# A change to a kernel

A Trainium2 kernel in Tile. Each change is traced through the code before it is run; then its result is given, and at the end why.

## The kernel

This version passes the check below. Parts that the changes do not touch are left out, as marked.

~~~python
from contextlib import ExitStack
import numpy as np
import concourse.bass as bass
import concourse.tile as tile
from concourse import mybir
from concourse._compat import with_exitstack
from concourse.masks import make_identity
F32 = mybir.dt.float32
BF16 = mybir.dt.bfloat16
I32 = mybir.dt.int32
U32 = mybir.dt.uint32
AF = mybir.ActivationFunctionType
ALU = mybir.AluOpType
AX = mybir.AxisListType
# ... lines 15 to 17 left out
P = 128
D = 256
KC = D // P
SEG = 512
TT = SEG // P
E = 64
F = 64
TOPK = 4
EPS = 1e-5
H = 16
# ... lines 28 to 33 stand in the diff
    shape = list(a.shape)
    shape[axis] = n
    return a.to_broadcast(shape)
def track(steps, lo, hi):
    return [(lo + (hi - lo) * n / len(steps), step) for n, step in enumerate(steps)]
def merge(*tracks):
    for _, step in sorted((s for t in tracks for s in t), key=lambda s: s[0]):
        step()
@with_exitstack
def hybrid_kernel(ctx: ExitStack, tc: tile.TileContext, a: dict, out: bass.AP):
    nc = tc.nc
    B, T, _ = a["x"].shape
    N = B * T
    NSEG = N // SEG
    SPB = T // SEG
    NS = a["swd"].shape[0] // P
    NPAGE = (N * TOPK + E * (P - 1)) // P
    NPAIR = (NPAGE + 1) // 2
    def seg_dram(t, i):
        b, s = divmod(i, SPB)
        return t[b, s * SEG : (s + 1) * SEG, :].rearrange("(t p) d -> p t d", p=P)
    const = ctx.enter_context(tc.tile_pool(name="const", bufs=1))
    dram = ctx.enter_context(tc.tile_pool(name="dram", bufs=1, space=DRAM))
    psum = ctx.enter_context(tc.tile_pool(name="psum", bufs=3, space=PSUM))
    def bank(tag, name, shape=None):
        return psum.tile(shape or [P, SEG], F32, tag=tag, bufs=2 if tag == "C" else 3, name=name)
    ident = const.tile([P, P], F32, name="ident")
    make_identity(nc, ident)
    eps_t = const.tile([P, 1], F32, name="eps_t")
    nc.vector.memset(eps_t, EPS)
    xs = [const.tile([P, TT, D], F32, name=f"x{i}") for i in range(NSEG)]
    nc.sync.dma_start(out=xs[0], in_=seg_dram(a["x"], 0))
    ones = const.tile([P, P], BF16, name="ones")
    nc.vector.memset(ones, 1.0)
    upper = const.tile([P, P], BF16, name="upper")
    nc.gpsimd.affine_select(
        out=upper, in_=ones, compare_op=ALU.is_ge, fill=0.0, base=-1,
        pattern=[[1, P]], channel_multiplier=-1,
    )
    experts_i = const.tile([P, E], I32, name="experts_i")
    nc.gpsimd.iota(experts_i, pattern=[[1, E]], base=0, channel_multiplier=0)
    experts = const.tile([P, E], F32, name="experts")
# ... lines 76 to 81 stand in the diff
    nc.vector.tensor_copy(out=pages, in_=pages_i)
    wr_sb = const.tile([P, KC, E], F32, name="wr_sb")
    rbias = const.tile([P, E], F32, name="rbias")
    WD = KC * 2 * F
    wx = dram.tile([E, P, WD + P], F32, name="wx")
    sent = dram.tile([NPAIR * P, 2, D], F32, name="sent")
    made = dram.tile([NPAIR * P, 2, D], F32, name="made")
    rows_sent = sent.rearrange("r j d -> (r j) d")
# ... lines 90 to 95 stand in the diff
    def load_router():
        nc.sync.dma_start(out=wr_sb, in_=a["router_w"].rearrange("(k p) f -> p k f", p=P))
        nc.sync.dma_start(out=rbias, in_=a["router_bias"].partition_broadcast(P))
    def load_shared(what):
        got = []
        for n, w in enumerate(("swg", "swu", "swd")):
            t = wide(n, f"{what}{w}").rearrange("p (k f) -> p k f", f=a[w].shape[1])
            nc.sync.dma_start(out=t, in_=a[w].rearrange("(k p) f -> p k f", p=P))
            got.append(t)
        return got
    def clear_pages(zeros, lo, hi):
        nc.sync.dma_start(
            out=sent[lo * P : hi * P].rearrange("(c p) j d -> p c (j d)", p=P),
            in_=bc(zeros, 1, hi - lo),
        )
    def lay_out_experts():
        for k in range(KC):
            for j, w in enumerate((a["wg"], a["wu"])):
                c = (k * 2 + j) * F
                nc.sync.dma_start(
                    out=wx[:, :, c : c + F],
                    in_=w[k * P : (k + 1) * P, :].rearrange("p (e f) -> e p f", f=F),
                )
        for h in range(2):
            nc.sync.dma_start(
                out=wx[:, h * F : (h + 1) * F, WD:],
                in_=a["wd"][:, h * P : (h + 1) * P].rearrange("(e f) d -> e f d", f=F),
# ... lines 123 to 129 stand in the diff
            st = pool.tile([P, 6], F32, tag="ln_st", name=f"st_{i}_{t}")
            nc.vector.bn_stats(out=st, in_=xt)
            nc.vector.bn_aggr(out=mv[:, t, :], in_=st)
# ... lines 133 to 144 stand in the diff
        for k in range(KC):
            tp = bank("B", f"tp_{i}_{k}", [P, n * P])
            for t in range(n):
                nc.tensor.transpose(
                    tp[:, t * P : (t + 1) * P], xn[:, t, k * P : (k + 1) * P], ident
                )
            nc.any.tensor_copy(out=xnT[:, k, :], in_=tp)
    class Ffn:
# ... lines 153 to 160 stand in the diff
            def norm():
                st["xn"] = layernorm(pool, [xs[i][:, t, :] for t in range(TT)], nm)
                self.xnT[i] = self.turned(i)
                transposed(st["xn"], TT, self.xnT[i], nm)
            def logits():
                xnT = self.xnT[i]
                lp = bank("B", f"lp_{nm}", [P, TT, E])
                for t in range(TT):
                    for k in range(KC):
                        nc.tensor.matmul(
                            lp[:, t, :], lhsT=xnT[:, k, t * P : (t + 1) * P], rhs=wr_sb[:, k, :],
                            start=(k == 0), stop=(k == KC - 1),
                        )
                lg = pool.tile([P, TT, E], F32, tag="lg", name=f"lg_{nm}")
                nc.scalar.copy(out=lg, in_=lp)
                st["lg"] = lg
            def pick():
                lg = st["lg"]
                sel = pool.tile([P, TT, E], F32, tag="sel", name=f"sel_{nm}")
                nc.vector.tensor_add(out=sel, in0=lg, in1=bc(rbias, 1, TT))
                m8 = pool.tile([P, TT, 8], F32, tag="m8", name=f"m8_{nm}")
                ix = pool.tile([P, TT, 8], U32, tag="ix", name=f"ix_{nm}")
                for t in range(TT):
                    nc.vector.max(out=m8[:, t, :], in_=sel[:, t, :])
                    nc.vector.max_index(out=ix[:, t, :], in_max=m8[:, t, :], in_values=sel[:, t, :])
                ixf = pool.tile([P, TT, TOPK], F32, tag="ixf", name=f"ixf_{nm}")
                nc.vector.tensor_copy(out=ixf, in_=ix[:, :, :TOPK])
                oh = pool.tile([P, TT, TOPK, E], BF16, tag="oh", bufs=1, name=f"oh_{nm}")
                nc.vector.tensor_tensor(
                    out=oh.rearrange("p t k e -> p (t k) e"), in0=bc(experts, 1, TT * TOPK),
                    in1=bc(ixf.rearrange("p t k -> p (t k)"), 2, E), op=ALU.is_equal,
                )
# ... lines 193 to 264 stand in the diff
                nc.vector.tensor_mul(out=tmp, in0=oh, in1=bc(v, 2, TOPK))
                got = self.keep.tile([P, TT * TOPK], F32, tag=what, name=f"{what}_{nm}")
                nc.vector.tensor_reduce(
                    out=got, in_=tmp.rearrange("p t k e -> p (t k) e"), axis=AX.X, op=ALU.add
                )
                return got
            def weigh():
                row = of_picked(st["oh"], st["pos"], "row")
                to, sl, pg = (
                    self.keep.tile([P, TT * TOPK], U32, tag=n, bufs=b, name=f"{n}_{nm}")
                    for n, b in (("to", None), ("to_sl", 2), ("to_pg", 2))
                )
                nc.vector.tensor_copy(out=to, in_=row)
                nc.vector.tensor_scalar(
                    out=sl, in0=to, scalar1=P - 1, scalar2=1,
                    op0=ALU.bitwise_and, op1=ALU.logical_shift_left,
                )
                nc.vector.tensor_scalar(
                    out=pg, in0=to, scalar1=P.bit_length() - 1, scalar2=1,
                    op0=ALU.logical_shift_right, op1=ALU.bitwise_and,
                )
                nc.vector.tensor_scalar(
                    out=to, in0=to, scalar1=P.bit_length(), scalar2=P.bit_length(),
                    op0=ALU.logical_shift_right, op1=ALU.logical_shift_left,
                )
                nc.vector.tensor_tensor(out=to, in0=to, in1=sl, op=ALU.bitwise_or)
                nc.vector.tensor_tensor(out=to, in0=to, in1=pg, op=ALU.bitwise_or)
                st["to"] = to
                w = of_picked(st["oh"], st["lg"], "w")
                wv = w.rearrange("p (t k) -> p t k", k=TOPK)
                mx = pool.tile([P, TT], F32, tag="mx", name=f"mx_{nm}")
                nc.vector.tensor_reduce(out=mx, in_=wv, axis=AX.X, op=ALU.max)
                nc.vector.tensor_sub(out=wv, in0=wv, in1=bc(mx, 2, TOPK))
                nc.scalar.activation(out=w, in_=w, func=AF.Exp)
                sm = pool.tile([P, TT], F32, tag="sm", name=f"sm_{nm}")
                nc.vector.tensor_reduce(out=sm, in_=wv, axis=AX.X, op=ALU.add)
                nc.vector.reciprocal(out=sm, in_=sm)
                nc.vector.tensor_mul(out=wv, in0=wv, in1=bc(sm, 2, TOPK))
                self.pick[i] = dict(to=to, w=w)
            def send(t):
                for k in range(TOPK):
                    c = t * TOPK + k
                    ins = nc.gpsimd.indirect_dma_start(
                        out=rows_sent[: pairs_until(i) * 2 * P, :],
                        out_offset=bass.IndirectOffsetOnAxis(ap=st["to"][:, c : c + 1], axis=0),
                        in_=st["xn"][:, t, :], in_offset=None,
                    )
                    group = f"sends_{self.name}"
                    tc.declare_no_dep(
# ... lines 314 to 320 stand in the diff
            def up(c):
                if c == 0:
                    st["h"] = self.pool.tile([P, NS, SEG], F32, tag="sh", bufs=1, name=f"sh_{nm}")
                s = slice(c * P, (c + 1) * P)
                g, u = bank("A", f"g_{nm}_{c}"), bank("A", f"u_{nm}_{c}")
                for ps, w in ((g, self.weights[0]), (u, self.weights[1])):
                    for k in range(KC):
                        nc.tensor.matmul(
                            ps, lhsT=w[:, k, s], rhs=self.xnT[i][:, k, :],
                            start=(k == 0), stop=(k == KC - 1),
                        )
                h = st["h"][:, c, :]
                nc.scalar.activation(out=h, in_=g, func=AF.Silu)
                nc.vector.tensor_mul(out=h, in0=u, in1=h)
            def down(q):
                o = bank("C", f"o_{nm}_{q}", [P, 2, D])
                for t in range(2):
                    s = slice((2 * q + t) * P, (2 * q + t + 1) * P)
                    for c in range(NS):
                        nc.tensor.matmul(
                            o[:, t, :], lhsT=st["h"][:, c, s], rhs=self.weights[2][:, c, :],
                            start=(c == 0), stop=(c == NS - 1),
                        )
                xt = xs[i][:, 2 * q : 2 * q + 2, :]
                nc.vector.tensor_add(out=xt, in0=o, in1=xt)
            return [lambda c=c: up(c) for c in range(NS)] + [
# ... lines 347 to 354 stand in the diff
                nm = f"{self.name}{p}"
                _, got = nc.values_load_multi_w_load_instructions(
                    self.owner[p : p + 1, :], engines=[SP], min_val=0, max_val=E - 1,
                    skip_runtime_bounds_check_because="place() counts at most E - 1 experts",
                )
                x = pool.tile([P, 2, D], F32, tag="rx", bufs=4, name=f"rx_{nm}")
                w = pool.tile([P, 4, D], F32, tag="R4", bufs=4, name=f"rw_{nm}")
                w = w.rearrange("p a d -> p (a d)")[:, : 2 * (WD + P)].rearrange("p (j c) -> p j c", j=2)
                nc.sync.dma_start(out=x, in_=sent[p * P : (p + 1) * P])
                for j, e in enumerate(got):
# ... lines 365 to 367 left out
                st[p] = dict(x=x, w=w)
            def up(p):
                nm, s = f"{self.name}{p}", st[p]
                tp = bank("B", f"rt_{nm}", [P, KC, 2, P])
# ... lines 372 to 376 left out
                xT = pool.tile([P, KC, 2, P], F32, tag="rxT", bufs=2, name=f"rxT_{nm}")
                nc.vector.tensor_copy(out=xT, in_=tp)
                s["xT"] = xT
            def mid(p):
                nm, s = f"{self.name}{p}", st[p]
                gu = bank("A", f"rg_{nm}", [P, 2, P])
# ... lines 383 to 388 left out
                act = pool.tile([P, 2, P], F32, tag="rs", bufs=2, name=f"rs_{nm}")
                nc.scalar.activation(out=act[F:], in_=gu[:F], func=AF.Silu)
                h = pool.tile([P, 2, P], F32, tag="rh", bufs=2, name=f"rh_{nm}")
# ... lines 392 to 394 left out
            def down(p):
                nm, s = f"{self.name}{p}", st.pop(p)
                y = pool.tile([P, 2, D], F32, tag="ry", bufs=2, name=f"ry_{nm}")
                for c in range(2):
                    r = slice(c * F, (c + 1) * F)
                    yp = bank("B", f"rp_{nm}_{c}", [P, 2, P])
# ... lines 401 to 408 left out
            def step(p):
                if p < NPAIR:
                    load(p)
                for d, f in ((2, up), (3, mid), (4, down)):
                    if 0 <= p - d < NPAIR:
                        f(p - d)
# ... lines 415 to 420 stand in the diff
                for k in range(TOPK):
# ... lines 422 to 428 stand in the diff
            def add(t):
                for k in range(TOPK):
                    c = t * TOPK + k
                    nc.vector.scalar_tensor_tensor(
                        out=xs[i][:, t, :], in0=got[t][:, k, :], scalar=s["w"][:, c : c + 1],
                        in1=xs[i][:, t, :], op0=ALU.mult, op1=ALU.add,
# ... lines 435 to 446 stand in the diff
        rvk = pa.tile([P, KC, 3 * D], F32, name="rvk")
        wout = pa.tile([P, KC, D], F32, name="wout")
        w_t = pa.tile([P, KC], F32, name="w_t")
        u_t = pa.tile([P, KC], F32, name="u_t")
        nc.sync.dma_start(out=rvk, in_=a["W_rvk"].rearrange("(k p) d -> p k d", p=P))
        nc.sync.dma_start(out=w_t, in_=a["time_decay"])
        nc.sync.dma_start(out=u_t, in_=a["time_first"])
        nc.sync.dma_start(out=wout, in_=a["W_out"].rearrange("(k p) d -> p k d", p=P))
        load_router()
        ffn.weights = load_shared("f1_")
        nc.sync.dma_start(out=xs[1], in_=seg_dram(a["x"], 1))
        zeros = pa.tile([P, 2 * D], F32, name="zeros")
        nc.vector.memset(zeros, 0.0)
        done = 0
        for i in range(NSEG):
            if i > 1:
# ... lines 463 to 479 stand in the diff
                        ps, lhsT=rvk[:, k, lo : lo + P], rhs=st["xnT"][:, k, :],
# ... lines 481 to 549 stand in the diff
                op = bank("B", f"op_{i}_{h}", [P, 2, D])
                for t in range(2):
                    c0 = (2 * h + t) * P
                    for hf in range(KC):
                        nc.tensor.matmul(
                            op[:, t, :], lhsT=st[f"y{hf}"][:, c0 : c0 + P], rhs=wout[:, hf, :],
                            start=(hf == 0), stop=(hf == KC - 1),
# ... lines 557 to 566 stand in the diff
        nc.vector.memset(pw16[:, :Z], 0.0)
        nc.vector.memset(pw16[:, Z : Z + 1], 1.0)
        nc.vector.tensor_copy(out=pw16[:, Z + 1 : Z + 2], in_=g16)
        n = 1
        while n < CH:
            nc.vector.tensor_scalar_mul(
                out=pw16[:, Z + n + 1 : Z + 2 * n + 1], in0=pw16[:, Z + 1 : Z + n + 1],
                scalar1=pw16[:, Z + n : Z + n + 1],
            )
# ... lines 576 to 585 stand in the diff
        pw = ctx.enter_context(tc.tile_pool(name="pw", bufs=2))
        NQ = T // QS
        CPQ = QS // CH
        two = [wide(n, f"b_w{n}").rearrange("p (n k d) -> p n k d", n=2, d=D) for n in range(3)]
        wq, wk, wv, wg, wo = (two[n // 2][:, n % 2] for n in range(5))
        for n, t in (("wq", wq), ("wk", wk), ("wv", wv), ("wg_b", wg), ("wo", wo)):
# ... lines 592 to 595 left out
        bv_bc = pb.tile([P, D], F32, name="bv_bc")
        bo_bc = pb.tile([P, D], F32, name="bo_bc")
# ... lines 598 to 615 left out
        nc.gpsimd.affine_select(
            out=hmask, in_=hmask, compare_op=ALU.is_ge, fill=0.0, base=0,
            pattern=[[-HD, HPB]], channel_multiplier=1,
        )
        nc.gpsimd.affine_select(
            out=hmask, in_=hmask, compare_op=ALU.is_ge, fill=0.0, base=HD - 1,
# ... lines 622 to 624 left out
        nc.vector.tensor_scalar_mul(out=hmean, in0=bc(hmask, 2, HD), scalar1=1.0 / HD)
# ... lines 626 to 628 left out
        def normed(b, s, what):
            xnT = pw.tile([P, KC, QS], F32, tag="xnTb", bufs=1, name=f"xnT_{what}{b}_{s}")
            tiles = [xtile(b, s * CPQ + t) for t in range(CPQ)]
            xn = layernorm(pw, tiles, f"{what}{b}_{s}")
            transposed(xn, CPQ, xnT, f"{what}{b}_{s}")
            return xnT
        def project_T(dst, w, xnT, func, bias, name):
            for m in range(KC):
                ps = bank("B", f"{name}_{m}", [P, QS])
                for k in range(KC):
                    nc.tensor.matmul(
                        ps, lhsT=w[:, k, m * P : (m + 1) * P], rhs=xnT[:, k, :],
# ... lines 641 to 645 left out
        def batch(b):
# ... lines 647 to 649 left out
            def enter(j):
                s, jj = divmod(j, CPQ)
                nm = f"{b}_{j}"
                if jj == 0:
                    xnT = normed(b, s, "b")
# ... lines 655 to 663 left out
                xnT, qT, kT = seg["xnT"], seg["qT"][:, :, c], seg["kT"][:, :, c]
# ... lines 665 to 687 left out
                new = pw.tile([P, KC, P], F32, tag="S", name=f"S_{nm}")
# ... lines 689 to 755 left out
            def stats():
                values(*state["before"])
                FM = 512
                mv = pw.tile([P, KC, 2], F32, tag="gmv", name=f"gmv_{b}")
                for k in range(KC):
                    st = pw.tile([P, T // FM, 6], F32, tag="gst", name=f"gst_{b}_{k}")
# ... lines 762 to 767 left out
                scale = pw.tile([P, KC], F32, tag="gscale", name=f"gscale_{b}")
# ... lines 769 to 776 left out
                nc.scalar.activation(out=scale, in_=vp, func=AF.Sqrt, bias=eps_t)
                nc.vector.reciprocal(out=scale, in_=scale)
                nc.vector.tensor_mul(out=scale, in0=scale, in1=cols["gn_w"])
                state.update(mean=mean, scale=scale)
            def output(s):
                mean, scale = state["mean"], state["scale"]
                c = slice(s * QS, (s + 1) * QS)
                for k in range(KC):
                    nc.vector.tensor_scalar(
                        out=retT[:, k, c], in0=retT[:, k, c], scalar1=mean[:, k : k + 1],
                        scalar2=scale[:, k : k + 1], op0=ALU.subtract, op1=ALU.mult,
                    )
                    nc.vector.scalar_tensor_tensor(
                        out=gT[:, k, c], in0=retT[:, k, c], scalar=cols["gn_b"][:, k : k + 1],
                        in1=gT[:, k, c], op0=ALU.add, op1=ALU.mult,
                    )
                for t in range(s * CPQ, (s + 1) * CPQ):
                    op = bank("C", f"op_{b}_{t}", [P, D])
                    for k in range(KC):
                        nc.tensor.matmul(
                            op, lhsT=gT[:, k, t * P : (t + 1) * P], rhs=wo[:, k, :],
                            start=(k == 0), stop=(k == KC - 1),
                        )
                    xt = xtile(b, t)
                    nc.gpsimd.tensor_add(out=xt, in0=xt, in1=bo_bc)
                    nc.vector.tensor_add(out=xt, in0=op, in1=xt)
            return (
                [lambda j=j, g=g: part(j, g) for j in range(T // CH) for g in range(H // 4)]
                + [stats]
                + [lambda s=s: output(s) for s in range(NQ)]
            )
        return batch
    keep = ctx.enter_context(tc.tile_pool(name="keep", bufs=NSEG))
    pf = ctx.enter_context(tc.tile_pool(name="pf", bufs=2))
    pg = ctx.enter_context(tc.tile_pool(name="pg", bufs=2))
    f1 = Ffn("f1_", pf, keep)
    f2 = Ffn("f2_", pf, keep)
    def right(name):
        return tc.tile_pool(name=name, bufs=2, side="right", reuse_waits="tile")
    LAST = NSEG - 1
# ... lines 817 to 826 stand in the diff
                at = FIRST + b * BATCH
                batches += track(batch(b), at, at + BATCH)
            steps, gathers = track(f1.routed(pr), 0, NPAIR + 4), f1.gathers(pg)
            end = NPAIR + 4
            merge(
                steps,
                track(f1.shared(LAST), 0.5, 30),
                *([s for s in t if s[0] < end] for t in gathers),
                [s for s in batches if s[0] < end],
            )
        with right("turned") as pt:
            f2.turned = lambda i: pt.tile([P, KC, SEG], F32, tag="xnT", bufs=NSEG, name=f"xnT_f2_{i}")
# ... lines 839 to 845 stand in the diff
                *routes,
            )
# ... lines 848 to 854 stand in the diff
                for i in range(SPB, NSEG):
                    side += f2.shared(i)
                gathers = f2.gathers(pg)
                for i in range(NSEG):
                    store = lambda i=i: nc.sync.dma_start(out=seg_dram(out, i), in_=xs[i])
                    gathers.append([(max(gathers[2 * i + 1][-1][0], NPAIR) + 0.1, store)])
                merge(track(f2.routed(pr), 0, NPAIR + 4), track(side, 0.5, NPAIR), *gathers)
def _columns(v):
    return np.ascontiguousarray(v.reshape(-1, P).T)
def _layout(i):
    A, Bn, F = "L0_attn_a_", "L0_attn_b_", "L0_ffn_"
    def flat(w):
        return np.ascontiguousarray(w.transpose(1, 0, 2).reshape(w.shape[1], -1))
    return {
        "x": i[A + "x"],
        "W_rvk": np.ascontiguousarray(i[A + "W_rvk"].T),
        "W_out": np.ascontiguousarray(i[A + "W_out"].T),
        "time_decay": _columns(i[A + "time_decay"]),
        "time_first": _columns(i[A + "time_first"]),
# ... lines 874 to 890 left out
        "wd": i[F + "wd"].reshape(-1, D),
# ... lines 892 to 895 left out
def kernel(**inputs):
# ... lines 897 to 906 left out
    shape = inputs["L0_attn_a_x"].shape
# ... lines 908 to 912 left out
~~~

## The check

Each version is built for the chip and then run in the instruction-level simulator with its race detector on. The run must end, and the outputs must be finite and agree with the reference within bounds. A version can fail by a data race, a semaphore race, a deadlock, NaN or inf, wrong values, a read of memory that it has not written, or a refusal by the build. The simulator fills memory that was never written with NaN and refuses most reads of bytes that still belong to an earlier tile. Tile gives a tile its slot at its first write; tiles of one tag take their slots in the order in which the code first writes them, while other ready work may be reordered; a deadlock over slots is found when the kernel is built.

## Change 1, to the kernel above

~~~diff
--- before.py
+++ after.py
@@ -28,6 +28,7 @@
 HD = D // H
 HPB = P // HD
 CH = 128
+CAP = 60.0
 QS = 256
 def bc(ap, axis, n):
     a = ap.unsqueeze(axis)
@@ -76,6 +77,11 @@
     nc.vector.tensor_copy(out=experts, in_=experts_i)
     none = const.tile([P, E], F32, name="none")
     nc.vector.memset(none, 0.0)
+    none_b = const.tile([P, E], BF16, name="none_b")
+    nc.vector.memset(none_b, 0.0)
+    first_row = const.tile([P, P], BF16, name="first_row")
+    nc.gpsimd.memset(first_row, 0.0)
+    nc.gpsimd.memset(first_row[0:1, :], 1.0)
     pages_i = const.tile([P, 2], I32, name="pages_i")
     nc.gpsimd.iota(pages_i, pattern=[[1, 2]], base=0, channel_multiplier=2)
     pages = const.tile([P, 2], F32, name="pages")
@@ -90,6 +96,7 @@
     rows_made = made.rearrange("r j d -> (r j) d")
     def pairs_until(i):
         return min(NPAIR, (((i + 1) * SEG * TOPK + E * (P - 1)) // P + 1) // 2)
+    PACE, LAG = 2, 4.2
     big = ctx.enter_context(tc.tile_pool(name="big", bufs=1))
     def wide(n, name):
         return big.tile([P, 4 * D], F32, tag=f"wide{n}", name=name)
@@ -123,7 +130,7 @@
             )
     W, Z = 2 * CH, CH - 1
     tab = dram.tile([P, H, W], F32, name="tab")
-    def layernorm(pool, tiles, i, xn=None):
+    def layernorm(pool, tiles, i):
         n = len(tiles)
         mv = pool.tile([P, n, 2], F32, tag="ln_mv", name=f"mv_{i}")
         for t, xt in enumerate(tiles):
@@ -133,12 +140,15 @@
         rstd = pool.tile([P, n], F32, tag="ln_rstd", name=f"rstd_{i}")
         nc.scalar.activation(out=rstd, in_=mv[:, :, 1], func=AF.Sqrt, bias=eps_t)
         nc.vector.reciprocal(out=rstd, in_=rstd)
-        if xn is None:
-            xn = pool.tile([P, n, D], F32, tag="ln_xn", name=f"xn_{i}")
+        off = pool.tile([P, n], F32, tag="ln_off", name=f"off_{i}")
+        nc.vector.scalar_tensor_tensor(
+            out=off, in0=mv[:, :, 0], scalar=-1.0, in1=rstd, op0=ALU.mult, op1=ALU.mult
+        )
+        xn = pool.tile([P, n, D], F32, tag="ln_xn", name=f"xn_{i}")
         for t, xt in enumerate(tiles):
-            nc.vector.tensor_scalar(
-                out=xn[:, t, :], in0=xt, scalar1=mv[:, t, 0:1], scalar2=rstd[:, t : t + 1],
-                op0=ALU.subtract, op1=ALU.mult,
+            nc.scalar.activation(
+                out=xn[:, t, :], in_=xt, func=AF.Identity, scale=rstd[:, t : t + 1],
+                bias=off[:, t : t + 1],
             )
         return xn
     def transposed(xn, n, xnT, i):
@@ -153,8 +163,8 @@
         def __init__(self, name, pool, keep):
             self.name, self.pool, self.keep = name, pool, keep
             self.xnT, self.pick, self.turned, self.weights = {}, {}, None, None
-            self.book = dict.fromkeys(("count", "full", "upto", "shift"), none)
-            self.book["owner"] = none[:, :2]
+            self.end, self.room = none, None
+            self.upto = self.keep.tile([P, NSEG, E], F32, tag="upto", bufs=1, name=f"upto_{name}")
         def route(self, i):
             pool, nm = self.pool, f"{self.name}{i}"
             st = {}
@@ -193,72 +203,62 @@
                 st["oh"] = oh
             def rank():
                 oh = st["oh"]
-                mask = pool.tile([P, TT, E], BF16, tag="mask", name=f"mask_{nm}")
-                with nc.allow_low_precision("sums of zeros and a one"):
-                    nc.vector.tensor_reduce(
-                        out=mask, in_=oh.rearrange("p t k e -> p t e k"), axis=AX.X, op=ALU.add
-                    )
                 rk = bank("B", f"rk_{nm}", [P, TT + 1, E])
-                for t in range(TT + 1):
-                    own = t < TT
-                    if own:
-                        nc.tensor.matmul(
-                            rk[:, t, :], lhsT=upper, rhs=mask[:, t, :], start=True, stop=(t == 0)
-                        )
-                    for s in range(t):
-                        nc.tensor.matmul(
-                            rk[:, t, :], lhsT=ones, rhs=mask[:, s, :],
-                            start=(not own and s == 0), stop=(s == t - 1),
-                        )
+                terms = []
+                for k in range(TOPK):
+                    for t in range(TT):
+                        terms.append((rk[:, t, :], upper, oh[:, t, k, :]))
+                        n = TT - t
+                        terms.append((rk[:, t + 1 :, :], ones, bc(oh[:, t, k, :], 1, n)))
+                room = bc(self.room if i else none_b, 1, TT + 1)
+                nc.tensor.matmul(rk, lhsT=first_row, rhs=room, start=True, stop=False)
+                for n, (o, l, r) in enumerate(terms):
+                    nc.tensor.matmul(o, lhsT=l, rhs=r, start=False, stop=n + 1 == len(terms))
                 st["rk"] = rk
             def place():
-                rk, old = st["rk"], self.book
-                def small(n, dt=F32, shape=(P, E)):
-                    return pool.tile(list(shape), dt, tag=f"bk_{n}", name=f"{n}_{nm}")
-                count, full = small("count"), small("full")
-                nc.vector.tensor_add(out=count, in0=rk[:, TT, :], in1=old["count"])
-                whole = small("whole", I32)
-                nc.vector.tensor_scalar_add(out=whole, in0=count, scalar1=float(P - 1))
+                rk, end = st["rk"], self.end
+                total = rk[:, TT, :]
+                def small(n, dt=F32):
+                    return pool.tile([P, E], dt, tag=f"bk_{n}", bufs=1, name=f"{n}_{nm}")
+                count = small("count", I32)
+                nc.vector.tensor_scalar_add(out=count, in0=total, scalar1=float(P - 1))
                 nc.vector.tensor_scalar(
-                    out=whole, in0=whole, scalar1=P.bit_length() - 1, scalar2=None,
+                    out=count, in0=count, scalar1=P.bit_length() - 1, scalar2=None,
                     op0=ALU.logical_shift_right,
                 )
-                nc.vector.tensor_copy(out=full, in_=whole)
-                new, upto, jump = small("new"), small("upto"), small("jump")
-                nc.vector.tensor_sub(out=new, in0=full, in1=old["full"])
+                new, jump, more = small("new"), small("jump"), small("more")
+                nc.vector.tensor_copy(out=new, in_=count)
+                upto = self.upto[:, i, :]
                 nc.vector.tensor_tensor_scan(
-                    out=upto, data0=none, data1=new, initial=old["upto"][:, E - 1 : E],
-                    op0=ALU.add, op1=ALU.add,
-                )
-                nc.vector.tensor_sub(out=jump, in0=upto, in1=full)
+                    out=upto, data0=none, data1=new,
+                    initial=self.upto[:, i - 1, E - 1 : E] if i else 0.0, op0=ALU.add, op1=ALU.add,
+                )
+                nc.vector.tensor_sub(out=jump, in0=upto, in1=new)
                 nc.vector.scalar_tensor_tensor(
-                    out=jump, in0=jump, scalar=float(P), in1=old["shift"],
-                    op0=ALU.mult, op1=ALU.subtract,
+                    out=jump, in0=jump, scalar=float(P), in1=end, op0=ALU.mult, op1=ALU.subtract
                 )
                 pos, far = (pool.tile([P, TT, E], F32, tag=n, name=f"{n}_{nm}") for n in ("pos", "far"))
-                nc.vector.tensor_add(out=pos, in0=rk[:, :TT, :], in1=bc(old["count"], 1, TT))
-                limit = small("limit")
-                nc.vector.tensor_scalar_mul(out=limit, in0=old["full"], scalar1=float(P))
-                nc.vector.tensor_tensor(out=far, in0=pos, in1=bc(limit, 1, TT), op=ALU.is_ge)
-                nc.vector.tensor_mul(out=far, in0=far, in1=bc(jump, 1, TT))
-                nc.vector.tensor_add(out=pos, in0=pos, in1=far)
-                nc.vector.tensor_add(out=pos, in0=pos, in1=bc(old["shift"], 1, TT))
-                shift = small("shift")
                 nc.vector.scalar_tensor_tensor(
-                    out=shift, in0=new, scalar=0.0, in1=jump, op0=ALU.is_gt, op1=ALU.mult
-                )
-                nc.vector.tensor_add(out=shift, in0=shift, in1=old["shift"])
-                before, ex = small("before", shape=(P, 2, E)), small("ex", shape=(P, 2))
-                nc.vector.tensor_tensor(
-                    out=before, in0=bc(upto, 1, 2), in1=bc(pages, 2, E), op=ALU.is_le
-                )
-                nc.vector.tensor_reduce(out=ex, in_=before, axis=AX.X, op=ALU.add)
-                nc.vector.scalar_tensor_tensor(
-                    out=ex, in0=ex, scalar=float(E), in1=ex, op0=ALU.is_lt, op1=ALU.mult
-                )
-                owner = small("owner", shape=(P, 2))
-                nc.vector.tensor_add(out=owner, in0=ex, in1=old["owner"])
-                self.book = dict(count=count, full=full, upto=upto, shift=shift, owner=owner)
+                    out=far, in0=rk[:, :TT, :], scalar=0.0, in1=bc(jump, 1, TT),
+                    op0=ALU.is_ge, op1=ALU.mult,
+                )
+                nc.vector.tensor_add(out=far, in0=far, in1=bc(end, 1, TT))
+                nc.vector.tensor_add(out=pos, in0=rk[:, :TT, :], in1=far)
+                if i + 1 < NSEG:
+                    nc.vector.scalar_tensor_tensor(
+                        out=more, in0=new, scalar=float(P), in1=jump, op0=ALU.mult, op1=ALU.add
+                    )
+                    nc.vector.scalar_tensor_tensor(
+                        out=more, in0=new, scalar=0.0, in1=more, op0=ALU.is_gt, op1=ALU.mult
+                    )
+                    self.end = pool.tile([P, E], F32, tag="bk_end", name=f"end_{nm}")
+                    nc.vector.tensor_add(out=self.end, in0=end, in1=more)
+                    self.room = pool.tile([P, E], BF16, tag="bk_room", name=f"room_{nm}")
+                    with nc.allow_low_precision("whole numbers from -127 to 0"):
+                        nc.vector.scalar_tensor_tensor(
+                            out=self.room, in0=new, scalar=-float(P), in1=total,
+                            op0=ALU.mult, op1=ALU.add,
+                        )
                 st["pos"] = pos
             def of_picked(oh, v, what):
                 tmp = pool.tile([P, TT, TOPK, E], F32, tag="tmp", bufs=1, name=f"{what}t_{nm}")
@@ -314,7 +314,7 @@
                         ins.ins, group=group, reason="each token has a row of its own"
                     )
                     tc.add_to_no_dep_group(group, ins.ins)
-            return [norm, logits, pick, rank, place, weigh] + [lambda t=t: send(t) for t in range(TT)]
+            return [norm, logits, pick, rank, place, weigh], [lambda t=t: send(t) for t in range(TT)]
         def shared(self, i):
             nm = f"{self.name}{i}"
             st = {}
@@ -347,8 +347,18 @@
                 lambda q=q: down(q) for q in range(TT // 2)
             ]
         def plan(self):
+            before = self.pool.tile([P, 2, NSEG * E], F32, tag="tmp", bufs=1, name=f"before_{self.name}")
+            nc.vector.tensor_tensor(
+                out=before, in0=bc(self.upto.rearrange("p s e -> p (s e)"), 1, 2),
+                in1=bc(pages, 2, NSEG * E), op=ALU.is_le,
+            )
+            taking = self.pool.tile([P, 2], F32, tag="taking", bufs=1, name=f"taking_{self.name}")
+            nc.vector.tensor_reduce(out=taking, in_=before, axis=AX.X, op=ALU.add)
             self.owner = self.pool.tile([P, 2], I32, tag="plan", bufs=1, name=f"owner_{self.name}")
-            nc.vector.tensor_copy(out=self.owner, in_=self.book["owner"])
+            nc.vector.tensor_copy(out=self.owner, in_=taking)
+            nc.vector.tensor_scalar(
+                out=self.owner, in0=self.owner, scalar1=E - 1, scalar2=None, op0=ALU.bitwise_and
+            )
         def routed(self, pool):
             st = {}
             def load(p):
@@ -415,6 +425,7 @@
             return [lambda p=p: step(p) for p in range(NPAIR + 4)]
         def gather(self, i, pool):
             nm, s = f"{self.name}{i}", self.pick[i]
+            ready = [min(NPAIR, pairs_until(i) + PACE * t) for t in range(TT)]
             got = {}
             def fetch(t):
                 y = pool.tile([P, TOPK, D], F32, tag="gy", bufs=3, name=f"gy_{nm}_{t}")
@@ -422,7 +433,7 @@
                     c = t * TOPK + k
                     nc.gpsimd.indirect_dma_start(
                         out=y[:, k, :], out_offset=None,
-                        in_=rows_made[: pairs_until(i) * 2 * P, :],
+                        in_=rows_made[: ready[t] * 2 * P, :],
                         in_offset=bass.IndirectOffsetOnAxis(ap=s["to"][:, c : c + 1], axis=0),
                     )
                 got[t] = y
@@ -435,12 +446,11 @@
                     )
             return [lambda t=t: fetch(t) for t in range(TT)], [lambda t=t: add(t) for t in range(TT)]
         def gathers(self, pool, last=NSEG):
-            at, out = 0, []
+            out = []
             for i in range(last):
-                at = max(at, pairs_until(i) + 5)
+                at = pairs_until(i) + 4.5
                 fetch, add = self.gather(i, pool)
-                out += [track(fetch, at, at + 8), track(add, at + 4.1, at + 12.1)]
-                at += 8
+                out += [track(fetch, at, at + PACE * TT), track(add, at + LAG, at + LAG + PACE * TT)]
             return out
     def stage_1(ctx: ExitStack, ffn, pf):
         pa = ctx.enter_context(tc.tile_pool(name="pa", bufs=1))
@@ -463,17 +473,23 @@
                 nc.sync.dma_start(out=xs[i], in_=seg_dram(a["x"], i))
             clear_pages(zeros, done, pairs_until(i))
             done = pairs_until(i)
-        nc.scalar.activation(out=w_t, in_=w_t, func=AF.Exp)
-        nc.vector.tensor_scalar_mul(out=w_t, in0=w_t, scalar1=-1.0)
+        w_neg = pa.tile([P, KC], F32, name="w_neg")
+        nc.scalar.activation(out=w_neg, in_=w_t, func=AF.Exp)
+        nc.vector.tensor_scalar_mul(out=w_t, in0=w_neg, scalar1=-1.0)
+        u_cap, cap = pa.tile([P, KC], F32, name="u_cap"), pa.tile([P, 1], F32, name="cap")
+        nc.vector.tensor_scalar(
+            out=u_cap, in0=u_t, scalar1=-1.0, scalar2=CAP, op0=ALU.mult, op1=ALU.add
+        )
+        nc.vector.memset(cap, CAP)
         carry = {}
         def wkv(i):
             st = {}
             def norm():
                 xn = layernorm(pf, [xs[i][:, t, :] for t in range(TT)], f"a{i}")
-                st["xnT"] = pa.tile([P, KC, SEG], F32, tag="xnTa", bufs=1, name=f"xnT_a{i}")
+                st["xnT"] = pa.tile([P, KC, SEG], F32, tag="xnTa", bufs=2, name=f"xnT_a{i}")
                 transposed(xn, TT, st["xnT"], f"a{i}")
             def project(hf, what):
-                ps = bank("B", f"rvk_{i}_{hf}_{what}")
+                ps = bank("A", f"rvk_{i}_{hf}_{what}")
                 lo = what * D + hf * P
                 for k in range(KC):
                     nc.tensor.matmul(
@@ -481,69 +497,62 @@
                         start=(k == 0), stop=(k == KC - 1),
                     )
                 return ps
-            def work(tag, hf, width=SEG, bufs=None):
+            def work(tag, hf, width=SEG, bufs=2):
                 return pa.tile([P, width], F32, tag=tag, bufs=bufs, name=f"{tag}_{i}_{hf}")
             def inputs(hf):
-                r, v, k = work("r", hf), work("v", hf), work("k", hf)
+                r, v, k = work("r", hf, bufs=3), work("v", hf, bufs=3), work("k", hf)
                 nc.scalar.copy(out=k, in_=project(hf, 2))
                 nc.scalar.copy(out=v, in_=project(hf, 1))
                 nc.scalar.activation(out=r, in_=project(hf, 0), func=AF.Sigmoid)
                 st[hf] = dict(r=r, v=v, k=k)
-            def maxima(hf):
+            def start(t, hf, n, first):
+                if i % SPB == 0:
+                    nc.vector.memset(t[:, 0:1], first)
+                else:
+                    nc.vector.tensor_copy(out=t[:, 0:1], in_=carry[hf][n][:, SEG:])
+                carry.setdefault(hf, {})[n] = t
+            def weights(hf):
                 s = st[hf]
-                k, u, w = s["k"], u_t[:, hf : hf + 1], w_t[:, hf : hf + 1]
-                o, p, q = (work(n, hf, SEG + 1) for n in "opq")
-                for n, (t, first) in enumerate(((o, -1e38), (p, 0.0), (q, 0.0))):
-                    if i % SPB == 0:
-                        nc.gpsimd.memset(t[:, 0:1], first)
-                    else:
-                        nc.gpsimd.tensor_copy(out=t[:, 0:1], in_=carry[hf][:, n : n + 1])
+                k = s["k"]
+                o = work("o", hf, SEG + 1)
+                start(o, hf, "o", -1e38)
                 nc.vector.tensor_tensor_scan(
-                    out=o[:, 1:], data0=w.to_broadcast([P, SEG]), data1=k, initial=o[:, 0:1],
-                    op0=ALU.add, op1=ALU.max,
-                )
-                before, after = o[:, :SEG], o[:, 1:]
-                a2, b1, a1, b2 = (work(n, hf) for n in ("a2", "b1", "a1", "b2"))
-                nc.vector.tensor_sub(out=a2, in0=before, in1=after)
-                nc.scalar.activation(out=a2, in_=a2, func=AF.Exp, bias=w)
-                nc.gpsimd.tensor_sub(out=b2, in0=k, in1=after)
-                nc.scalar.activation(out=b2, in_=b2, func=AF.Exp)
-                nc.gpsimd.tensor_sub(out=b1, in0=k, in1=before)
-                nc.vector.tensor_scalar(
-                    out=a1, in0=b1, scalar1=u, scalar2=0.0, op0=ALU.add, op1=ALU.max
-                )
-                nc.scalar.activation(out=a1, in_=a1, func=AF.Exp, scale=-1.0)
-                nc.vector.tensor_scalar(
-                    out=b1, in0=b1, scalar1=u, scalar2=0.0, op0=ALU.add, op1=ALU.min
-                )
-                nc.scalar.activation(out=b1, in_=b1, func=AF.Exp)
-                s.update(o=o, p=p, q=q, a1=a1, b1=b1, a2=a2, b2=b2)
+                    out=o[:, 1:], data0=w_t[:, hf : hf + 1].to_broadcast([P, SEG]), data1=k,
+                    initial=o[:, 0:1], op0=ALU.add, op1=ALU.max,
+                )
+                nc.vector.tensor_sub(out=k, in0=k, in1=o[:, :SEG])
+                a2, b2, c = (work(n, hf) for n in ("a2", "b2", "c"))
+                nc.scalar.activation(out=a2, in_=k, func=AF.Relu, bias=w_neg[:, hf : hf + 1])
+                nc.scalar.activation(
+                    out=b2, in_=k, func=AF.Relu, scale=-1.0, bias=w_t[:, hf : hf + 1]
+                )
+                nc.scalar.activation(
+                    out=c, in_=k, func=AF.Relu, scale=-1.0, bias=u_cap[:, hf : hf + 1]
+                )
+                nc.scalar.activation(out=a2, in_=a2, func=AF.Exp, scale=-1.0)
+                nc.scalar.activation(out=b2, in_=b2, func=AF.Exp, scale=-1.0)
+                nc.scalar.activation(out=c, in_=c, func=AF.Exp, scale=-1.0, bias=cap)
+                s.update(a2=a2, b2=b2, c=c)
             def sums(hf):
                 s = st[hf]
-                v, p, q, a2, b2 = (s[n] for n in ("v", "p", "q", "a2", "b2"))
+                v, a2, b2, c = (s[n] for n in ("v", "a2", "b2", "c"))
+                p, q = work("p", hf, SEG + 1), work("q", hf, SEG + 1)
+                start(q, hf, "q", 0.0)
+                start(p, hf, "p", 0.0)
                 nc.vector.tensor_tensor_scan(
                     out=q[:, 1:], data0=a2, data1=b2, initial=q[:, 0:1], op0=ALU.mult, op1=ALU.add
                 )
-                nc.gpsimd.tensor_mul(out=b2, in0=b2, in1=v)
+                nc.vector.tensor_mul(out=b2, in0=b2, in1=v)
                 nc.vector.tensor_tensor_scan(
                     out=p[:, 1:], data0=a2, data1=b2, initial=p[:, 0:1], op0=ALU.mult, op1=ALU.add
                 )
-                if (i + 1) % SPB:
-                    carry[hf] = work(f"carry{hf}", hf, 3, bufs=2)
-                    for n, t in enumerate((s["o"], p, q)):
-                        nc.gpsimd.tensor_copy(out=carry[hf][:, n : n + 1], in_=t[:, SEG:])
-            def ratio(hf):
-                s = st[hf]
-                r, v, p, q, a1, b1 = (s[n] for n in ("r", "v", "p", "q", "a1", "b1"))
-                y = pa.tile([P, SEG], F32, tag=f"y{hf}", name=f"y_{i}_{hf}")
-                num, den = s["a2"], s["b2"]
-                nc.vector.tensor_mul(out=den, in0=a1, in1=q[:, :SEG])
-                nc.vector.tensor_add(out=den, in0=den, in1=b1)
-                nc.gpsimd.tensor_mul(out=num, in0=a1, in1=p[:, :SEG])
-                nc.gpsimd.tensor_mul(out=b1, in0=b1, in1=v)
-                nc.gpsimd.tensor_add(out=num, in0=num, in1=b1)
+                y = pa.tile([P, SEG], F32, tag=f"y{hf}", bufs=2, name=f"y_{i}_{hf}")
+                num, den = a2, b2
+                nc.vector.tensor_add(out=den, in0=c, in1=q[:, :SEG])
                 nc.vector.reciprocal(out=den, in_=den)
-                nc.gpsimd.tensor_mul(out=num, in0=num, in1=r)
+                nc.vector.tensor_mul(out=num, in0=c, in1=v)
+                nc.vector.tensor_add(out=num, in0=num, in1=p[:, :SEG])
+                nc.vector.tensor_mul(out=num, in0=num, in1=s["r"])
                 nc.vector.tensor_mul(out=y, in0=num, in1=den)
                 st[f"y{hf}"] = y
             def output(h):
@@ -557,10 +566,7 @@
                         )
                 xt = xs[i][:, 2 * h : 2 * h + 2, :]
                 nc.vector.tensor_add(out=xt, in0=op, in1=xt)
-            steps = [norm]
-            for hf in range(KC):
-                steps += [lambda f=f, hf=hf: f(hf) for f in (inputs, maxima, sums, ratio)]
-            return steps + [lambda h=h: output(h) for h in range(TT // 2)]
+            return norm, inputs, weights, sums, output
         g16 = const.tile([H, 1], F32, name="g16")
         nc.sync.dma_start(out=g16, in_=a["gamma"])
         pw16 = pf.tile([H, W], F32, tag="lg", name="pw16")
@@ -576,10 +582,23 @@
             n *= 2
         nc.sync.dma_start(out=tab.rearrange("m h w -> h m w"), in_=bc(pw16, 1, P))
         lay_out_experts()
-        for s in wkv(0) + ffn.route(0):
-            s()
-        for i in range(NSEG - 1):
-            merge(track(ffn.shared(i), 0.5, 1), track(wkv(i + 1) + ffn.route(i + 1), 0.5, 1))
+        tracks = []
+        for i in range(NSEG):
+            norm, inputs, weights, sums, output = wkv(i)
+            at = 2 * i
+            tracks.append([(at - 2.9, norm)])
+            for hf in range(KC):
+                tracks.append([
+                    (at + hf - 2 + 0.1 * n, lambda f=f, hf=hf: f(hf))
+                    for n, f in ((0, inputs), (10, weights), (20, sums))
+                ])
+            tracks.append(track([lambda f=output, h=h: f(h) for h in range(TT // 2)], at + 1.6, at + 1.7))
+            choose, send = ffn.route(i)
+            tracks.append(track(choose, at + 1.8, at + 3.3))
+            tracks.append(track(send, at + 3.3, at + 3.4))
+            if i + 1 < NSEG:
+                tracks.append(track(ffn.shared(i), at + 2.2, at + 4.2))
+        merge(*tracks)
         ffn.plan()
     def stage_2(ctx: ExitStack):
         pb = ctx.enter_context(tc.tile_pool(name="pb", bufs=1))
@@ -817,10 +836,11 @@
     BATCH = 40
     FIRST = pairs_until(SPB - 1) + 18
     with ExitStack() as held:
-        with right("pr1") as pr:
-            f1.turned = lambda i: pr.tile([P, KC, SEG], F32, tag="R4", bufs=4, name=f"xnT_f1_{i}")
+        with right("turned1") as pt, ExitStack() as inner:
+            f1.turned = lambda i: pt.tile([P, KC, SEG], F32, tag="xnT", bufs=3, name=f"xnT_f1_{i}")
             with ExitStack() as own:
                 stage_1(own, f1, pf)
+            pr = inner.enter_context(right("pr1"))
             batch = stage_2(held)
             batches = []
             for b in range(B):
@@ -839,7 +859,8 @@
             routes = []
             for i in range(NSEG - SPB):
                 at = FIRST + (1 + i / SPB) * BATCH
-                routes.append(track(f2.route(i), at, at + BATCH / SPB))
+                choose, send = f2.route(i)
+                routes.append(track(choose + send, at, at + BATCH / SPB))
             merge(
                 *([s for s in t if s[0] >= end] for t in gathers),
                 [s for s in batches if s[0] >= end],
@@ -848,7 +869,8 @@
             held.close()
             f2.weights = load_shared("f2_")
             for i in range(NSEG - SPB, NSEG):
-                merge(track(f2.route(i), 0, 1), track(f2.shared(i - NSEG + SPB), 0, 1))
+                choose, send = f2.route(i)
+                merge(track(choose + send, 0, 1), track(f2.shared(i - NSEG + SPB), 0, 1))
             f2.plan()
             with tc.tile_pool(name="pr2", bufs=2, reuse_waits="tile") as pr:
                 side = []
~~~

### Trace

**Step 1. Hunks in order.**
- Constants: CAP = 60.0. New const tiles `none_b` and `first_row`. PACE and LAG are named.
- `layernorm`: a new tile `ln_off`, the normalising op moves to ScalarE Identity, and the `xn` argument goes.
- `Ffn.__init__`: `book` is replaced by `end`, `room` and `upto` (pool keep, tag "upto", bufs=1).
- `rank`/`place`: the mask is gone. One accumulation group now fills `rk` (bank B), seeded with `room`. Page bookkeeping is rewritten.
- `route` returns two lists. `plan` derives the owner from `upto`.
- `gather`/`gathers`: `ready[t]`, fixed pace.
- Stage 1: new `w_neg`, `u_cap`, `cap`. `project` uses bank A. `work` defaults to bufs=2. `carry` now holds whole tiles. Steps are software-pipelined by time.
- Call sites: pools `turned1` and `pr1`, and `choose + send`.

**Step 2. `layernorm`.** Who writes `off` before ScalarE reads it? The VectorE line `out=off, in0=mv[:, :, 0], scalar=-1.0, in1=rstd` gives -mean·rstd. Identity then gives x·rstd - mean·rstd, the same value as before. The scale and bias are [P,1] operands, which ScalarE takes. No printed caller passed `xn`.

**Step 3. `rank` in PSUM.** `rk` is [128, 5, 64] fp32, 1280 bytes, inside one bank. The first matmul covers all 320 columns with `start=True`, so each later `start=False` write adds on a set bit, as the Trainium skill's PSUM page describes. For t=0 the ones term covers `rk[:, 1:, :]` with n=4; for t=3 it covers `rk[:, 4:, :]` with n=1. Shapes agree. `first_row` has ones in row 0 only, so the seed is `room[0, e]` on every partition. Its two memsets overlap, but both write one tile, so Tile orders the second behind the first. The last term carries the stop.

**Step 4. `place` arithmetic.** Take segment 0 with 130 tokens for an expert: total=130, count=(130+127)>>7=2, new=2, room=130-256=-126. Next segment with 3 tokens: ranks are -126..-124, all negative, so pos = rk + end; total=-123, (-123+127)>>7=0, new=0, and end is kept. A non-negative rank gets end+jump = (upto-new)·128, the start of the new pages. `room` stays in -127..0, exact in bf16. Each VectorE instruction here has a single PSUM input. `self.end` starts as `none`, and i=0 uses `none_b`, both memset.

**Step 5. `plan`.** `before` counts flat (segment, expert) entries with upto <= page. The first entry above the page has new>0, and its index & 63 is the expert. Past the end the count is NSEG·64, which masks to 0. Every segment's `self.upto[:, i, :]` is written by its scan before this.

**Step 6. Tag "upto", bufs=1, two owners.** Can f2's tile block f1's? f1's last read is in `f1.plan()`, at the end of stage 1; f2's first write is in its first `place`, later in the code. A slot is taken at first write, so the order is consistent.

**Step 7. Gathers.** With pu = pairs_until(i), fetch t runs at pu+4.5+2t, after the step that writes pair pu+2t. `ready[t]` needs pairs only up to pu+2t-1. For tag gy, fetches at 0, 2, 4 and an add at 4.2 make three live tiles; the next fetch at 6 (or the next segment's at 8) follows an add. Three slots suffice.

**Step 8. WKV algebra.** After `tensor_sub(out=k, in0=k, in1=o[:, :SEG])`, a2 = exp(-relu(k'-w)) and b2 = exp(-relu(w-k')), the old factors. c = exp(min(60, k'+u)), the ratio of old b1 to a1, capped. At the first token o=-1e38: c=e^60, p=q=0, so y=r·v; a2=0. All finite.

**Step 9. Pipeline order.** Let h = 2i+hf. `inputs` runs at h-2, `weights` at h-1, `sums` at h. At equal times the stable sort keeps track order: sums(h), weights(h+1), inputs(h+2). Tiles r and v of h are done before those of h+2 begin, with 3 slots. k spans inputs(h) to weights(h), and 2 slots suffice. The ordinary work tiles do not clash.

**Step 10. The o, p, q carry.** `o = work("o", hf, SEG + 1)` uses tag "o" for both halves, with bufs=2. Its first write is in `start`: `memset(t[:, 0:1], first)` when `i % SPB == 0`, otherwise `tensor_copy(out=t[:, 0:1], in_=carry[hf][n][:, SEG:])`. With SPB=2:
- h=0 (i=0, hf=0): memset, slot 0.
- h=1 (i=0, hf=1): memset, slot 1.
- h=2 (i=1, hf=0): the copy writes the new o and reads o of h=0.

Which slot can the copy take? o of h=0 is still read by this very copy. o of h=1 is still to be read by the h=3 copy, which comes later and belongs to a tile of the same tag. Neither is free. The slot of h=0 is released only after all its accessors, this copy among them, and the copy cannot issue before it has a slot. That is a cycle.

**Step 11. Does something break the cycle?** The removed code copied the column into separate `carry{hf}` tiles with bufs=2, so the old o could be released before the new one was written. The new `carry.setdefault(hf, {})[n] = t` keeps the whole tile live into h+2, which needs three slots for two halves. `pa.tile(..., tag=tag, bufs=bufs)` receives the bare "o", with no half in the tag. No write to o precedes the copy. q and p have the same pattern in `sums`: `start(q, ...)` and `start(p, ...)` write first from the tile two steps back. Reordering other ready work frees no slot, since first writes of one tag keep code order.

**Step 12. Does the branch run?** It needs SPB = T // SEG > 1. T is not printed. The `(i + 1) % SPB` test, `BATCH / SPB` and `(1 + i / SPB)` pacing point to several segments per sequence. With SPB=1 every segment would memset and the cycle would vanish.

**Step 13. The rest.** `turned1` has 3 slots: xnT of i=3 is written from 7.8, while shared(0) ends by 4.2. In tag ln_xn, the sends at 2i+3.3 precede the next route norm at 2i+3.8, and the WKV norm between them takes the other slot. Neither adds a cycle.

**Step 14. Weighing.** The bookkeeping, PSUM group and algebra hold. The slot cycle on "o" at the first carried segment is met on every schedule once SPB > 1, and the builder finds slot deadlocks before any run. The forecast is a deadlock at build; what doubt remains is the unprinted T.

Verdict before the run: it deadlocks (chance of passing: 9 in 100).

### Result

The version deadlocked.

~~~text
DeadlockException: Deadlock detected!
Tile o_1_0_355 (needed by I-356, InstTensorCopy from kernel.py::512) is waiting for a slot of tag 'o' of pool 'pa' (bufs=2); all of that tag's slots are held by o_0_0_235, o_0_1_313.
Tile q_1_0_468 (needed by I-469, InstTensorCopy from kernel.py::512) is waiting for a slot of tag 'q' of pool 'pa' (bufs=2); all of that tag's slots are held by q_0_0_300, q_0_1_342.
Tile p_1_0_467 (needed by I-470, InstTensorCopy from kernel.py::512) is waiting for a slot of tag 'p' of pool 'pa' (bufs=2); all of that tag's slots are held by p_0_0_299, p_0_1_341.
Tile k_2_0_496 (needed by I-500, InstTensorCopy from kernel.py::504) is waiting for a slot of tag 'k' of pool 'pa' (bufs=2); all of that tag's slots are held by k_1_0_328, k_1_1_370.
Tile rvk_2_1_0_654 (needed by I-655, InstMatmult from kernel.py::495) is waiting for a slot of tag 'A' of pool 'psum' (bufs=3); all of that tag's slots are held by rvk_2_0_2_497, rvk_2_1_1_650, rvk_2_1_2_646.
Tile v_2_1_644 (needed by I-653, InstTensorCopy from kernel.py::505) is waiting for a slot of tag 'v' of pool 'pa' (bufs=3); all of that tag's slots are held by v_1_0_327, v_1_1_369, v_2_0_495.
Tile b_w0_3150 (needed by I-3153, InstDMACopy from kernel.py::611) is waiting for a slot of tag 'wide0' of pool 'big' (bufs=1); all of that tag's slots are held by f1_swg_134.
Tile b_w1_3151 (needed by I-3155, InstDMACopy from kernel.py::611) is waiting for a slot of tag 'wide1' of pool 'big' (bufs=1); all of that tag's slots are held by f1_swu_136.
Tile b_w2_3152 (needed by I-3157, InstDMACopy from kernel.py::611) is waiting for a slot of tag 'wide2' of pool 'big' (bufs=1); all of that tag's slots are held by f1_swd_138.
If the tiles on a line above must be live at the same time, raise bufs= for their tag or give some of them another tag.
  line 931, in kernel: with tile.TileContext(nc) as tc:
~~~

## Trying a fix

Steps 10 and 11 found it: `o_1_0` waits at its `tensor_copy` while `o_0_0` and `o_0_1` hold both slots; `q_1_0` and `p_1_0` likewise. The k, v, A and wide lines follow from it. A third slot supplies the new tile's place.

~~~diff
--- before.py
+++ after.py
@@ -515,5 +515,5 @@
                 s = st[hf]
                 k = s["k"]
-                o = work("o", hf, SEG + 1)
+                o = work("o", hf, SEG + 1, bufs=3)
                 start(o, hf, "o", -1e38)
                 nc.vector.tensor_tensor_scan(
@@ -537,5 +537,5 @@
                 s = st[hf]
                 v, a2, b2, c = (s[n] for n in ("v", "a2", "b2", "c"))
-                p, q = work("p", hf, SEG + 1), work("q", hf, SEG + 1)
+                p, q = (work(n, hf, SEG + 1, bufs=3) for n in "pq")
                 start(q, hf, "q", 0.0)
                 start(p, hf, "p", 0.0)
~~~

Half-step 2 takes the third slot and copies from half-step 0, whose tile then has no accessor left; half-step 3 takes that slot, and so on. Three extra tiles of 513 fp32 values add 6156 bytes per partition to `pa`. The total beside left-out allocations is not fully printed, and value or race faults could have hidden behind the deadlock. The traced bookkeeping and slot orders elsewhere hold, so a pass is likely. Chance of passing: 82 in 100.

The patched version passed the check.

The run confirms that three slots end the deadlock and that no fault behind it fails the check; the patched version was not run on a chip. It cures the fault and keeps the pipelined schedule and the whole-tile carry, giving up only 6156 bytes of tile data per partition, and slightly more once each slot is padded to a multiple of 32 bytes. Putting the half into the three tags, with two slots each, would be another place to mend, at twice that extra space.

## Why change 1 failed

The rule that decides the case comes from the stated check: a tile gets its slot at its first write, and tiles of one tag are first written in code order. A first write that also reads an older tile of its tag therefore needs a slot beside that tile's. Before the change, the separate `carry{hf}` tiles took the last columns out, so no first write of `o`, `p` or `q` read an older tile of its own tag.

On a chip. The build stops while the instructions are being ordered, so no program exists and nothing reaches a chip.

The trace in hindsight. The forecast was right, and by the real cause: step 10 decided it, with step 11 extending it to `q` and `p`. Step 13 has one false phrase: the WKV norm "between them", of the sends at 2i+3.3 and the norm at 2i+3.8. That norm is `at - 2.9` for segment i+3, so 2i+3.1, before the sends. The ln_xn finding survives, because the sends still precede the next route norm. Step 10's "With SPB=2" was an assumption, since T is not printed; step 12 said so. The failing build shows the copy branch ran at i=1, so SPB exceeds 1, though its value stays open. The patched version's pass agrees with step 14 that the bookkeeping, the PSUM group and the algebra hold.

To carry over. When a change carries whole tiles of a rotating tag from one iteration to the next instead of copying the needed column out, count the tiles live at the new tile's first write, over every index that shares the tag. If that write itself reads the old tile, the old tile counts as well.
